# A change to a kernel

A Trainium2 kernel in Tile for eight cores. Each change is traced through the code before it is run; then its result is given, and at the end why.

## The inputs

From the reference program:

~~~python
kernel_name = 'mk_xattn_seq_d1_seqx_r4_c247e5'
~~~

The reference program's inputs, by name, type and shape, before any split over the cores:

~~~text
x: bfloat16 [64, 128, 512]
ctx_2048: bfloat16 [64, 128, 512]
L0_xattn_ln1_w: bfloat16 [512]
L0_xattn_ln1_b: bfloat16 [512]
L0_xattn_ln2_w: bfloat16 [512]
L0_xattn_ln2_b: bfloat16 [512]
L0_xattn_maa_x: bfloat16 [512]
L0_xattn_maa_w: bfloat16 [512]
L0_xattn_maa_k: bfloat16 [512]
L0_xattn_maa_v: bfloat16 [512]
L0_xattn_maa_r: bfloat16 [512]
L0_xattn_maa_g: bfloat16 [512]
L0_xattn_maa_w1: bfloat16 [512, 160]
L0_xattn_maa_w2: bfloat16 [5, 32, 512]
L0_xattn_time_decay: bfloat16 [512]
L0_xattn_decay_w1: bfloat16 [512, 64]
L0_xattn_decay_w2: bfloat16 [64, 512]
L0_xattn_faaaa: bfloat16 [32, 16, 1]
L0_xattn_Wr: bfloat16 [512, 512]
L0_xattn_Wk: bfloat16 [512, 512]
L0_xattn_Wv: bfloat16 [512, 512]
L0_xattn_Wg: bfloat16 [512, 512]
L0_xattn_Wo: bfloat16 [512, 512]
L0_xattn_gn_w: bfloat16 [512]
L0_xattn_gn_b: bfloat16 [512]
L0_xattn_fmaa_k: bfloat16 [512]
L0_xattn_fmaa_r: bfloat16 [512]
L0_xattn_fWk: bfloat16 [512, 512]
L0_xattn_fWr: bfloat16 [512, 512]
L0_xattn_fWv: bfloat16 [512, 512]
~~~

## The kernel

This version passes the check below. Parts that the changes do not touch are left out, as marked.

~~~python
import numpy as np
import concourse.tile as tile
import concourse.bass as bass
from concourse import mybir
AF = mybir.ActivationFunctionType
AL = mybir.AluOpType
BF = mybir.dt.bfloat16
F32 = mybir.dt.float32
U16 = mybir.dt.uint16
I32 = mybir.dt.int32
PRE = "L0_xattn_"
NU = 4
def input_shard_spec():
    sh = (("core_a", "core_b", "hbm"), None, None)
    return {"x": sh, "ctx_2048": sh}
def _consts():
    p = np.arange(128)
# ... lines 18 to 47 stand in the diff
    cf[:, 8:10] = -0.5
    return cb, cf
def kernel(tc, ins, outs):
    nc = tc.nc
    V, A, PO, PE = nc.vector, nc.scalar, nc.gpsimd, nc.tensor
    pe_order = lambda: tc.manual_schedule(engines={mybir.EngineType.PE})
    W = {k[len(PRE):]: v for k, v in ins.items() if k.startswith(PRE)}
    x, ctx = ins["x"], ins["ctx_2048"]
    cbn, cfn = _consts()
    NB = cbn.shape[1]
    cb_d = nc.inline_tensor(cbn)
    cf_d = nc.inline_tensor(cfn)
    def dap(h, off, ap):
        return bass.AP(h.tensor if hasattr(h, "tensor") else h, off, ap)
    from contextlib import ExitStack
# ... lines 63 to 80 stand in the diff
            xn[u] = np_.tile([128, 2, 512], BF, name="xn", tag="xn")
            nc.sync.dma_start(out=xn[u][:], in_=x[2 * u:2 * u + 2].rearrange("b p c -> p b c"))
        load_x(0)
# ... lines 84 to 94 stand in the diff
        dw1p = wp.tile([128, 4, 128], BF, name="dw1p")
        dw2p = wp.tile([128, 512], BF, name="dw2p")
        PO.memset(dw1p[:], 0.0)
        for f, nm in enumerate("wkvrg"):
            pb = 64 * (f % 2)
            nc.sync.dma_start(out=w2p[pb:pb + 32, f // 2, :], in_=W["maa_w2"][f])
            nc.sync.dma_start(out=w2p[pb + 32:pb + 33, f // 2, :], in_=dap(W["maa_" + nm], 0, [[512, 1], [1, 512]]))
        nc.sync.dma_start(out=dw1p[:, :, 0:64], in_=W["decay_w1"].rearrange("(k p) c -> p k c", p=128))
        nc.sync.dma_start(out=dw2p[0:64, :], in_=W["decay_w2"][:, :])
# ... lines 104 to 123 stand in the diff
        C = {n: (cb[:, a:b] if b <= NE else tmpc[:, a - NE:b - NE]) for n, (a, b) in off.items()}
        ident = C["id"]
        nh2 = cf[:, 8:10]
        w1p = wp.tile([128, 4, 3, 128], BF, name="w1p")
        w1x = wp.tile([128, 4, 3, 128], BF, name="w1x")
        PO.memset(w1p[:], 0.0)
        for f in range(5):
            pb = 64 * (f % 2)
            V.tensor_copy(out=w1p[:, :, f // 2, pb:pb + 32], in_=w1n[:, :, 32 * f:32 * f + 32])
# ... lines 133 to 174 stand in the diff
            gb = GB()
            fl = gb[:].rearrange("p a b -> p (a b)")
            with pe_order():
                for kt in range(4):
                    for co in range(4):
                        PE.transpose(fl[:, kt * 512 + co * 128: kt * 512 + co * 128 + 128], wnat[n][:, co, kt * 128:kt * 128 + 128], ident)
            dst = t_[:].rearrange("p a b -> p (a b)")
            if n == "fWv":
                A.activation(out=dst, in_=fl, func=AF.Copy, scale=0.5)
            elif k % 2 == 0:
                A.activation(out=dst, in_=fl, func=AF.Copy)
            else:
                V.tensor_copy(out=dst, in_=fl)
            wT[n] = t_
        def layernorm(src, tag):
            st = sp.tile([128, 2, 6], F32, name="st", tag="st")
# ... lines 191 to 202 left out
        def ln_transpose(xh, u, wn, bn, r, tag):
            gb = GB()
# ... lines 205 to 216 left out
            sx = s1.tile([128, 4, 2, 128], BF, name="sx" + tag, tag="sx" + tag)
            xsv = xs[:].rearrange("p g b t -> p (g b) t")
            V.tensor_tensor(out=sx[:].rearrange("p g b t -> p (g b) t"), in0=xsv[:, :, 1:129], in1=xsv[:, :, 2:130], op=AL.subtract)
            return xs, sx
        def proj_cm(wn, xm):
            g = G()
            f = flat(g)
            with pe_order():
                for cg in range(4):
                    for kt in range(4):
                        PE.matmul(f[:, cg * 256:cg * 256 + 256], lhsT=wT[wn][:, kt, cg * 128:cg * 128 + 128], rhs=xm[:, kt].rearrange("p b t -> p (b t)"), start=kt == 0, stop=kt == 3)
            return g
        def proj_tm(wn, xm, xres=None):
            g = G()
            with pe_order():
                for b in range(2):
                    if xres is not None:
                        PE.matmul(g[:, b, :], lhsT=ident, rhs=xres[:, b, :], start=True, stop=False)
                    for kt in range(4):
                        PE.matmul(g[:, b, :], lhsT=xm[:, kt, b, :], rhs=wT[wn][:, kt, :], start=(kt == 0 and xres is None), stop=kt == 3)
# ... lines 237 to 245 stand in the diff
            yield
            xs, sx = ln_transpose(xh, u, "ln1_w", "ln1_b", 1, "1")
            xsd = xs[:].rearrange("p g b t -> p (g b) t")[:, :, 2:130]
            yield
            g = G()
            f = flat(g)
            with pe_order():
                for tau in range(3):
                    for kt in range(4):
                        PE.matmul(f[:, tau * 256:tau * 256 + 256], lhsT=w1p[:, kt, tau, :], rhs=xs[:, kt, :, 2:130], start=kt == 0, stop=False)
                        PE.matmul(f[:, tau * 256:tau * 256 + 256], lhsT=w1x[:, kt, tau, :], rhs=sx[:, kt].rearrange("p b t -> p (b t)"), start=False, stop=kt == 3)
            tsb = s1.tile([128, 3, 256], BF, name="tsb", tag="tsb")
            A.activation(out=tsb[:].rearrange("p a b -> p (a b)"), in_=f[:, 0:768], func=AF.Tanh, bias=cf[:, 6:7])
            yield
            def mix(fi, name, add):
                g = G()
                f = flat(g)
                pb = 64 * (fi % 2)
# ... lines 264 to 270 stand in the diff
                x_ = m_
                add.tensor_tensor(out=x_[:].rearrange("p g b t -> p (g b) t"), in0=m_[:].rearrange("p g b t -> p (g b) t"), in1=xsd, op=AL.add)
                return x_
            sxw = mix(0, "w", None)
            yield
            xk = mix(1, "k", V)
            yield
            xr = mix(3, "r", PO)
            yield
            xv = mix(2, "v", V)
            yield
            xg = mix(4, "gg", PO)
            yield
            g = G()
            with pe_order():
                for kt in range(4):
                    PE.matmul(g[:, 0, 0:256], lhsT=dw1p[:, kt, :], rhs=xs[:, kt, :, 2:130], start=kt == 0, stop=False)
                    PE.matmul(g[:, 0, 0:256], lhsT=dw1p[:, kt, :], rhs=sxw[:, kt].rearrange("p b t -> p (b t)"), start=False, stop=kt == 3)
            th = T8("th", cols=256)
            A.activation(out=th[:], in_=g[:, 0, 0:256], func=AF.Tanh, bias=cf[:, 7:8])
            yield
# ... lines 292 to 329 stand in the diff
                    q_ = (cg * 2 + b) * 4
# ... lines 331 to 409 stand in the diff
            S = s1.tile([128, 4, 8, 32], BF, name="S", tag="S")
            for b in range(2):
                PO.tensor_tensor(out=S[:, 0, :, :].rearrange("p (g b) (h v) -> p g b h v", b=2, h=2)[:, :, b], in0=s0c[:, 2 * u + b].unsqueeze(2).to_broadcast([128, 4, 2, 16]),
                                 in1=C["hm"].rearrange("p (h v) -> p h v", h=2).unsqueeze(1).to_broadcast([128, 4, 2, 16]), op=AL.mult)
            for j in range(3):
                tmp = sp.tile([128, 8, 32], F32, name="stmp", tag="stmp")
# ... lines 416 to 484 stand in the diff
            g = proj_cm("Wg", xg)
            tg = T8("tg", s1)
            A.activation(out=tg[:], in_=flat(g), func=AF.Tanh, scale=0.5)
            sg = tg
            V.scalar_tensor_tensor(out=sg[:], in0=tg[:], scalar=1.0, in1=flat(g), op0=AL.add, op1=AL.mult)
            yield
# ... lines 491 to 497 stand in the diff
            A.activation(out=sq[:], in_=flat(g), func=AF.Square)
            yield
            g = G()
            with pe_order():
                for q in range(4):
                    for cg in range(4):
                        PE.matmul(g[32 * q:32 * q + 32, 0, 0:64], lhsT=C["V"][:, 32 * cg:32 * cg + 32], rhs=sq[:, q * 256 + cg * 64:q * 256 + cg * 64 + 64], start=cg == 0, stop=cg == 3)
            nv = lambda n, dt=F32: s1.tile([128, 64], dt, name=n, tag=n)
            v_, hv_, y_, a_, rb_ = nv("nv"), nv("nh"), nv("ny"), nv("na"), nv("nr", BF)
            V.tensor_scalar(out=v_[:], in0=g[:, 0, 0:64], scalar1=1e-5, scalar2=None, op0=AL.add)
            i_ = nv("ni", I32)
            V.tensor_scalar(out=i_[:], in0=v_[:].bitcast(I32), scalar1=1, scalar2=None, op0=AL.logical_shift_right)
            V.tensor_scalar(out=y_[:].bitcast(I32), in0=i_[:], scalar1=-1, scalar2=0x5f3759df, op0=AL.mult, op1=AL.add)
            V.tensor_scalar(out=hv_[:], in0=v_[:], scalar1=-0.5, scalar2=None, op0=AL.mult)
            for it in range(2):
                V.tensor_tensor(out=a_[:], in0=y_[:], in1=y_[:], op=AL.mult)
                V.tensor_tensor(out=a_[:], in0=a_[:], in1=hv_[:], op=AL.mult)
                V.scalar_tensor_tensor(out=(y_ if it == 0 else rb_)[:], in0=a_[:], scalar=1.5, in1=y_[:], op0=AL.add, op1=AL.mult)
            yield
            g = G()
            f = flat(g)
# ... lines 519 to 535 stand in the diff
                yield
            g = proj_tm("Wo", yg, xn[u])
            x2 = s1.tile([128, 2, 512], BF, name="x2", tag="x2")
            A.activation(out=x2[:].rearrange("p b c -> p (b c)"), in_=flat(g), func=AF.Copy)
            xh = layernorm(x2, "2")
            yield
# ... lines 542 to 548 stand in the diff
                        V.tensor_scalar(out=m_[:, cg], in0=sx[:, cg], scalar1=vc[nm][:, cg:cg + 1], scalar2=None, op0=AL.mult)
                else:
                    eng.tensor_tensor(out=m_[:].rearrange("p g b t -> p g (b t)"), in0=sx[:].rearrange("p g b t -> p g (b t)"), in1=vc[nm].unsqueeze(2).to_broadcast([128, 4, 256]), op=AL.mult)
                eng.tensor_tensor(out=x_[:].rearrange("p g b t -> p (g b) t"), in0=m_[:].rearrange("p g b t -> p (g b) t"), in1=xsd, op=AL.add)
                return x_
            xk2 = mix2("fmaa_k", "k2", V)
            xr2 = mix2("fmaa_r", "r2", PO)
            yield
            if u == 0:
                prep("fWk", 0)
                yield
            g = proj_cm("fWk", xk2)
            kk = s1.tile([128, 4, 2, 128], BF, name="kk", tag="kk")
            kr = g8(kk)
            A.activation(out=kr, in_=flat(g), func=AF.Relu)
            V.tensor_tensor(out=kr, in0=kr, in1=kr, op=AL.mult)
            yield
            if u == 0:
# ... lines 567 to 573 stand in the diff
                prep("fWv", 0)
                yield
# ... lines 576 to 586 stand in the diff
                    cc.wait_inc(recv, 16, acquire=[every[:]])
                nc.sync.dma_start(out=ov[:, 2 * u + bb].rearrange("r p c -> p r c"), in_=every[:])
            yield
        gens = [unit(u) for u in range(NU)]
        late_done = False
        LAG = 20
        last = -LAG
        active = []
        step = 0
        nxt = 0
        while active or nxt < NU:
            if nxt < NU and len(active) < 2 and step >= last + LAG:
                last = step
                active.append(gens[nxt])
                nxt += 1
            if step == 1:
                late_consts()
            for g_ in list(active):
                try:
                    next(g_)
                except StopIteration:
                    active.remove(g_)
            step += 1
~~~

## The check

Each version is built for the chip and then run in the instruction-level simulator with its race detector on. The run must end, and the outputs must be finite and agree with the reference within bounds. A version can fail by a data race, a semaphore race, a deadlock, NaN or inf, wrong values, a read of memory that it has not written, or a refusal by the build. The simulator fills memory that was never written with NaN and refuses most reads of bytes that still belong to an earlier tile. Tile gives a tile its slot at its first write; tiles of one tag take their slots in the order in which the code first writes them, while other ready work may be reordered; a deadlock over slots is found when the kernel is built.

## Change 1, to the kernel above

~~~diff
--- before.py
+++ after.py
@@ -18,30 +18,47 @@
     ident = np.eye(128)
     s = np.arange(128)[:, None]
     t = np.arange(128)[None, :]
-    cols = []
-    for B in (16, 8, 4, 2):
-        base = (t // B) * B
-        hi = (t % (2 * B)) >= B
-        cols.append(np.where(hi, (s >= base) & (s <= t - 1), (s >= t + 1) & (s <= base + B - 1)) * -1.0)
-    c0 = (t // 32) * 32
-    cols.append(((s >= c0) & (s <= t - 1)) * -1.0)
-    cols.append(((s >= t + 1) & (s <= c0 + 31)) * -1.0)
-    T = np.concatenate(cols, 1)
+    T = np.zeros((32, 192))
+    def col(c, rng, sign):
+        for q in rng:
+            T[q, c] += sign
+    def lev(tok, B):
+        b0 = (tok // B) * B
+        return range(b0, tok) if tok & B else range(tok + 1, b0 + B)
+    for a in range(16):
+        sb, l8 = a // 8, a % 8
+        col(a, lev(16 + a, 16), -1)
+        col(16 + a, lev(16 * sb + 8 + l8, 8), -1)
+        col(128 + a, lev(a, 16), -1)
+        col(176 + a, lev(16 * sb + l8, 8), -1)
+    for tok in range(32):
+        pz, b0 = tok % 8, tok - tok % 8
+        if pz >= 5:
+            col(32 + tok, range(b0 + 4, tok), -1)
+        elif 1 <= pz <= 3:
+            col(32 + tok, range(tok, b0 + 4), 1)
+        if 4 <= pz <= 6:
+            col(144 + tok, range(b0 + 4, tok + 1), 1)
+        elif pz <= 2:
+            col(144 + tok, range(tok + 1, b0 + 4), -1)
+        col(64 + tok, range(0, tok), -1)
+        col(96 + tok, range(tok + 1, 32), -1)
+    T = np.tile(T, (4, 1))
     D = -1.0 * ((s // 32) == np.arange(4)[None, :])
     J = np.eye(128) - ((p[:, None] // 16) == (p[None, :] // 16)) / 16.0
     V = np.concatenate([((cg * 8 + p[:, None] // 16) == np.arange(32)[None, :]) / 16.0 for cg in range(4)], 1)
     E16 = np.concatenate([(p[:, None] % 32) == (cg * 8 + p[None, :] // 16) for cg in range(4)], 1)
     hm = ((p[:, None] // 16) % 2) == (np.arange(32)[None, :] // 16)
-    ev = np.tile((np.arange(128) % 2 == 0)[None, :], (128, 1))
-    m = p[:, None] % 16
+    BO = (p[:, None] // 16) == (p[None, :] // 16)
     l = np.arange(16)[None, :]
-    m4 = ((m // 4) == (l // 4)) & (m <= l)
-    cb = np.concatenate([ident, T, D, J, V, hm, E16, ev, ~ev, m4], 1).astype(np.float32)
+    m16 = p[:, None] % 16
+    m8 = ((l // 8) == (m16 // 8)) & ((m16 % 8) < (l % 8))
+    cb = np.concatenate([ident, T, D, J, V, hm, E16, BO, m8], 1).astype(np.float32)
     cf = np.zeros((128, 12), np.float32)
     cf[:, 0] = (p // 16) % 2 == 0
     cf[:, 1] = (p // 16) % 2 == 1
     for q in range(4):
-        cf[:, 2 + q] = (p // 32 == q) * 0.5
+        cf[:, 2 + q] = (p // 32 == q) * 1.0
     cf[32, 6] = 20.0
     cf[96, 6] = 20.0
     cf[64, 7] = 20.0
@@ -63,18 +80,21 @@
     with ExitStack() as es:
         wp = es.enter_context(tc.sbuf_pool(name="wp", bufs=1))
         sp = es.enter_context(tc.sbuf_pool(name="sp", bufs=2))
+        tmp_ = es.enter_context(tc.sbuf_pool(name="tmp_", bufs=2))
         s1 = es.enter_context(tc.sbuf_pool(name="s1", bufs=1))
+        wnp = es.enter_context(tc.sbuf_pool(name="wnp", bufs=1))
         np_ = es.enter_context(tc.sbuf_pool(name="np", bufs=2))
         pp = es.enter_context(tc.psum_pool(name="pp", bufs=4))
+        dp = es.enter_context(tc.tile_pool(name="dp", bufs=2, space=bass.MemoryType.DRAM))
         def G():
             return pp.tile([128, 2, 512], F32, name="g", tag="g")
         def GB():
             return pp.tile([128, 2, 1024], BF, name="gb", tag="g")
         def flat(g):
             return g[:].rearrange("p a b -> p (a b)")
-        NE = 1188
+        NE = 612
         cb = wp.tile([128, NE], BF, name="cb")
-        tmpc = np_.tile([128, 2048], BF, name="tmpc", tag="wn")
+        tmpc = wnp.tile([128, 4096], BF, name="tmpc", tag="wn")
         cf = wp.tile([128, 12], F32, name="cf")
         xn = {}
         def load_x(u):
@@ -84,11 +104,13 @@
         PO.dma_start(out=cb[:, 0:128], in_=cb_d[:, 0:128])
         nc.sync.dma_start(out=cf[:], in_=cf_d[:, :])
         rows = wp.tile([128, 128], BF, name="rows")
-        vnames = ["ln1_w", "ln1_b", "maa_x", "ln2_w", "ln2_b", "fmaa_k", "fmaa_r", "gn_b", "faaaa"]
+        vnames = ["ln1_w", "ln1_b", "maa_x", "ln2_w", "ln2_b", "fmaa_k", "fmaa_r", "gn_b", "gn_w"]
         for i, n in enumerate(vnames):
             nc.sync.dma_start(out=rows[4 * i:4 * i + 4, :], in_=dap(W[n], 0, [[128, 4], [1, 128]]))
         for b in range(8):
             nc.scalar.dma_start(out=rows[36 + 8 * b:44 + 8 * b, :], in_=dap(ctx, 65536 * b, [[128, 8], [1, 128]]))
+        rows2 = wp.tile([16, 128], BF, name="rows2")
+        nc.scalar.dma_start(out=rows2[:].rearrange("p (r c) -> p r c", r=4), in_=dap(W["faaaa"], 0, [[32, 16], [0, 4], [1, 32]]))
         w1n = tmpc[:, 800:1440].rearrange("p (k c) -> p k c", k=4)
         nc.sync.dma_start(out=w1n, in_=W["maa_w1"].rearrange("(k p) c -> p k c", p=128))
         w2p = wp.tile([128, 3, 512], BF, name="w2p")
@@ -104,20 +126,22 @@
         nc.sync.dma_start(out=dw2p[64:65, :], in_=dap(W["time_decay"], 0, [[512, 1], [1, 512]]))
         PO.dma_start(out=cb[:, 128:NE], in_=cb_d[:, 128:NE])
         PO.dma_start(out=tmpc[:, 0:NB - NE], in_=cb_d[:, NE:NB])
-        gnwB = tmpc[:, 1440:1952]
-        nc.sync.dma_start(out=gnwB, in_=dap(W["gn_w"], 0, [[0, 128], [1, 512]]))
         wnat = {}
         for n in ("Wk", "Wr", "Wv", "Wg", "Wo", "fWk", "fWr", "fWv"):
             if n == "Wv":
                 load_x(1)
-            wnat[n] = np_.tile([128, 4, 512], BF, name="wn" + n, tag="wn")
-            nc.sync.dma_start(out=wnat[n][:], in_=W[n].rearrange("(o p) c -> p o c", p=128))
+            if n in ("Wk", "Wv", "Wo", "fWr"):
+                wpair = wnp.tile([128, 2, 4, 512], BF, name="wn" + n, tag="wn")
+                wnat[n] = wpair[:, 0]
+            else:
+                wnat[n] = wpair[:, 1]
+            nc.sync.dma_start(out=wnat[n], in_=W[n].rearrange("(o p) c -> p o c", p=128))
         s0c = wp.tile([128, 8, 4, 16], BF, name="s0c")
         for b in range(8):
             nc.sync.dma_start(out=s0c[:, b], in_=dap(ctx, 65536 * b + 1024, [[16, 128], [2048, 4], [1, 16]]))
         o = 0
         off = {}
-        for n, w in (("id", 128), ("T", 768), ("D", 4), ("J", 128), ("V", 128), ("hm", 32), ("E", 512), ("ev", 128), ("od", 128), ("m4", 16)):
+        for n, w in (("id", 128), ("T", 192), ("D", 4), ("J", 128), ("V", 128), ("hm", 32), ("E", 512), ("BO", 128), ("m8", 16)):
             off[n] = (o, o + w)
             o += w
         assert off["E"][0] == NE
@@ -133,42 +157,37 @@
         vec = wp.tile([128, 100], F32, name="vec")
         gv = GB()
         PE.transpose(gv[:, 0, 0:100], rows[0:100, :], ident[0:100, 0:100])
+        PE.transpose(gv[:, 1, 0:16], rows2[:], ident[0:16, 0:16])
         V.tensor_copy(out=vec[:], in_=gv[:, 0, 0:100])
+        us = wp.tile([128, 16], F32, name="us")
+        V.tensor_copy(out=us[:], in_=gv[:, 1, 0:16])
         vc = {n: vec[:, 4 * i:4 * i + 4] for i, n in enumerate(vnames)}
         for kt in range(4):
             V.tensor_scalar(out=w1x[:, kt], in0=w1p[:, kt], scalar1=vc["maa_x"][:, kt:kt + 1], scalar2=None, op0=AL.mult)
         gnb2 = wp.tile([128, 4], F32, name="gnb2")
         V.tensor_scalar(out=gnb2[:], in0=vc["gn_b"], scalar1=0.5, scalar2=None, op0=AL.mult)
+        gnw2 = wp.tile([128, 4], F32, name="gnw2")
+        V.tensor_scalar(out=gnw2[:], in0=vc["gn_w"], scalar1=0.5, scalar2=None, op0=AL.mult)
         cview = vec[:, 36:100].rearrange("p (b r g) -> p g b r", b=8, r=2)
-        UR = wp.tile([128, 4, 128], BF, name="UR")
-        UM = wp.tile([128, 4, 2, 128], BF, name="UM")
-        mask4 = wp.tile([128, 16, 16], U16, name="mask4")
+        BU = wp.tile([128, 16, 128], BF, name="BU")
+        mask8 = wp.tile([128, 16], U16, name="mask8")
         EQ = wp.tile([128, 4, 4, 128], BF, name="EQ")
         def late_consts():
-            for cg in range(4):
-                u_ = vc["faaaa"][:, cg:cg + 1]
-                V.scalar_tensor_tensor(out=UR[:, cg], in0=C["ev"], scalar=u_, in1=C["od"], op0=AL.mult, op1=AL.add)
-                for bb in range(2):
-                    V.scalar_tensor_tensor(out=UM[:, cg, bb], in0=C["od"], scalar=u_, in1=C["ev"], op0=AL.mult, op1=AL.add)
-            V.tensor_copy(out=mask4[:], in_=C["m4"].unsqueeze(1).to_broadcast([128, 16, 16]))
-            eg = gnwB
-            V.tensor_tensor(out=eg, in0=C["E"], in1=gnwB, op=AL.mult)
+            for st_ in range(16):
+                V.tensor_scalar(out=BU[:, st_], in0=C["BO"], scalar1=us[:, st_:st_ + 1], scalar2=None, op0=AL.mult)
+            V.tensor_copy(out=mask8[:], in_=C["m8"])
             for q in range(4):
-                V.tensor_scalar(out=EQ[:, q].rearrange("p a b -> p (a b)"), in0=eg, scalar1=cf[:, 2 + q:3 + q], scalar2=None, op0=AL.mult)
-        def zt(name, shape):
-            r = []
-            for z in range(1):
-                t_ = wp.tile(shape, BF, name=f"{name}{z}")
-                PO.memset(t_[:], 0.0)
-                r.append(t_)
-            return r
-        K8 = zt("K8", [128, 64, 2, 16])
-        K4 = zt("K4", [128, 64, 80])
-        K2 = zt("K2", [128, 64, 2, 16])
-        KZ = zt("KZ", [128, 64, 2, 16])
-        R4 = zt("R4", [128, 64, 2, 8])
-        VE = zt("VE", [128, 2, 512])
-        VO = zt("VO", [128, 2, 512])
+                V.tensor_scalar(out=EQ[:, q].rearrange("p a b -> p (a b)"), in0=C["E"], scalar1=cf[:, 2 + q:3 + q], scalar2=None, op0=AL.mult)
+        Kp = wp.tile([128, 5, 8, 16, 32], BF, name="Kp")
+        V.memset(Kp[:], 0.0)
+        Vbd = wp.tile([128, 2, 8, 512], BF, name="Vbd")
+        PO.memset(Vbd[:], 0.0)
+        Sbd = wp.tile([128, 32, 4, 32], BF, name="Sbd")
+        PO.memset(Sbd[:], 0.0)
+        Asb = wp.tile([128, 32, 64], BF, name="Asb")
+        PO.memset(Asb[:], 0.0)
+        E = wp.tile([128, 208, 32], BF, name="E")
+        PO.memset(E[:, 176:208], 0.0)
         wT = {}
         def prep(n, k):
             t_ = wp.tile([128, 4, 512], BF, name="T" + n)
@@ -237,9 +256,10 @@
             return g
         def T8(name, pool=None, cols=1024):
             return (pool or sp).tile([128, cols], BF, name=name, tag=name)
+        gj = lambda a: a.rearrange("p (g j t) -> p g j t", j=4, g=8)
+        perm = lambda a: a.rearrange("p (j g t) -> p g j t", j=4, g=8)
         g8 = lambda t_: t_[:].rearrange("p g b t -> p (g b t)")
         def unit(u):
-            z = 0
             if u >= 2:
                 load_x(u)
             xh = layernorm(xn[u], "1")
@@ -264,7 +284,7 @@
                 with pe_order():
                     for cg in range(4):
                         PE.matmul(f[:, cg * 256:cg * 256 + 256], lhsT=w2p[pb:pb + 33, fi // 2, cg * 128:cg * 128 + 128], rhs=tsb[pb:pb + 33, fi // 2, :], start=True, stop=True)
-                m_ = s1.tile([128, 4, 2, 128], BF, name="m" + name, tag="m" + name)
+                m_ = sx if name == "gg" else s1.tile([128, 4, 2, 128], BF, name="m" + name, tag="m" + name)
                 V.tensor_tensor(out=g8(m_), in0=f, in1=g8(sx), op=AL.mult)
                 if add is None:
                     return m_
@@ -292,38 +312,39 @@
             g = G()
             for b in range(2):
                 PE.matmul(g[:, b, :], lhsT=th[0:65, b * 128:b * 128 + 128], rhs=dw2p[0:65, :], start=True, stop=True)
-            eww0 = T8("eww0", s1)
-            A.activation(out=eww0[:], in_=flat(g), func=AF.Exp)
-            eww = T8("eww",s1)
-            V.tensor_scalar(out=eww[:], in0=eww0[:], scalar1=1e4, scalar2=None, op0=AL.min)
+            eww = T8("eww", s1)
+            A.activation(out=eww[:], in_=flat(g), func=AF.Exp)
+            V.tensor_scalar(out=eww[:], in0=eww[:], scalar1=25.0, scalar2=None, op0=AL.min)
             yield
             if u == 0:
                 prep("Wk", 1)
                 yield
-            g = proj_cm("Wk", xk)
-            kb = T8("kb", s1)
-            A.activation(out=kb[:], in_=flat(g), func=AF.Copy)
-            kh = [T8("ke", s1), T8("ko", s1)]
-            for h in range(2):
-                V.tensor_scalar(out=kh[h][:], in0=kb[:], scalar1=cf[:, h:h + 1], scalar2=None, op0=AL.mult)
-            yield
-            E = s1.tile([128, 6, 8, 128], BF, name="E", tag="E")
+            def tok_to_chunk(wn, xm, name, out):
+                g = proj_tm(wn, xm)
+                tm = tmp_.tile([128, 32, 32], BF, name=name, tag="tm")
+                for b in range(2):
+                    A.activation(out=tm[:].rearrange("p (cg b i) c -> p b cg (i c)", cg=4, b=2)[:, b], in_=g[:, b, :].rearrange("p (cg c) -> p cg c", cg=4), func=AF.Copy)
+                V.transpose(out=out.rearrange("p t x -> p x t"), in_=tm[:])
+            kT = s1.tile([128, 32, 32], BF, name="kT", tag="kT")
+            tok_to_chunk("Wk", xk, "ktm", kT[:])
+            yield
             Dsb = sp.tile([128, 32], F32, name="Dsb", tag="Dsb")
-            for cg in range(4):
+            for Gx in range(8):
+                cg, b = Gx // 2, Gx % 2
                 g = G()
-                for b in range(2):
-                    PE.matmul(g[:, b, :], lhsT=eww[:, b * 512 + cg * 128:b * 512 + cg * 128 + 128], rhs=C["T"][:, 0:512], start=True, stop=True)
-                A.activation(out=E[:, 0:4, 2 * cg:2 * cg + 2, :].rearrange("p l g t -> p g l t"), in_=g[:].rearrange("p b (l t) -> p b l t", l=4), func=AF.Exp)
-                if cg % 2 == 1:
+                with pe_order():
+                    for i in range(4):
+                        for j in range(4):
+                            c_ = b * 512 + cg * 128 + i * 32
+                            PE.matmul(g[32 * j:32 * j + 32, i // 2, (i % 2) * 192:(i % 2) * 192 + 192], lhsT=eww[32 * j:32 * j + 32, c_:c_ + 32], rhs=C["T"][32 * j:32 * j + 32, :], start=True, stop=True)
+                for a in range(2):
+                    gin = g[:, a, 0:384].rearrange("p (i c) -> p i c", i=2)
+                    x0 = Gx * 4 + 2 * a
+                    A.activation(out=E[:, 0:176, x0:x0 + 2].rearrange("p t x -> p x t"), in_=gin[:, :, 0:176], func=AF.Exp)
+                for i in range(4):
+                    A.activation(out=E[:, 176:208, Gx * 4 + i].rearrange("p (s t) -> p s t", s=2)[:, :, 0:8], in_=g[:, i // 2, (i % 2) * 192 + 176:(i % 2) * 192 + 192].rearrange("p (s t) -> p s t", s=2), func=AF.Exp)
+                if cg % 2 == 1 and b == 1:
                     yield
-            for cp in range(2):
-                g = G()
-                for c2 in range(2):
-                    cg = 2 * cp + c2
-                    for b in range(2):
-                        PE.matmul(g[:, c2, b * 256:b * 256 + 256], lhsT=eww[:, b * 512 + cg * 128:b * 512 + cg * 128 + 128], rhs=C["T"][:, 512:768], start=True, stop=True)
-                A.activation(out=E[:, 4:6, 4 * cp:4 * cp + 4, :].rearrange("p l g t -> p g l t"), in_=g[:].rearrange("p a (b l t) -> p (a b) l t", b=2, l=2), func=AF.Exp)
-            yield
             g = G()
             for cg in range(4):
                 for b in range(2):
@@ -331,79 +352,62 @@
                     PE.matmul(g[:, 0, q_:q_ + 4], lhsT=eww[:, b * 512 + cg * 128:b * 512 + cg * 128 + 128], rhs=C["D"], start=True, stop=True)
             A.activation(out=Dsb[:], in_=g[:, 0, 0:32], func=AF.Exp)
             yield
-            Ef = [E[:, lv].rearrange("p g t -> p (g t)") for lv in range(6)]
-            K16 = s1.tile([128, 32, 2, 16], BF, name="K16", tag="K16")
-            KF = s1.tile([128, 64, 2, 16], BF, name="KF", tag="KF")
-            UMf = UM[:].rearrange("p g b t -> p (g b t)")
-            for h in range(2):
-                k_ = kh[h][:]
-                r32 = lambda a: a.rearrange("p (x c) -> p x c", c=32)
-                r16 = lambda a: a.rearrange("p (x c) -> p x c", c=16)
-                r8 = lambda a: a.rearrange("p (x c) -> p x c", c=8)
-                r44 = lambda a: a.rearrange("p (x q r) -> p x q r", q=4, r=4)
-                V.tensor_tensor(out=K16[:, :, h, :], in0=r32(k_)[:, :, 0:16], in1=r32(Ef[0])[:, :, 0:16], op=AL.mult)
-                V.tensor_tensor(out=K8[z][:, :, h, 0:8], in0=r16(k_)[:, :, 0:8], in1=r16(Ef[1])[:, :, 0:8], op=AL.mult)
-                V.tensor_tensor(out=K4[z][:].rearrange("p x (a c) -> p (x a) c", c=40)[:, :, 16 * h:16 * h + 4], in0=r8(k_)[:, :, 0:4], in1=r8(Ef[2])[:, :, 0:4], op=AL.mult)
-                V.tensor_tensor(out=K2[z][:, :, h, :].rearrange("p x (q r) -> p x q r", q=4)[:, :, :, 0:2], in0=r44(k_)[:, :, :, 0:2], in1=r44(Ef[3])[:, :, :, 0:2], op=AL.mult)
-                PO.tensor_tensor(out=KF[:, :, h, :], in0=r16(k_), in1=r16(UMf), op=AL.mult)
-                V.tensor_copy(out=KZ[z][:, :, h, :].rearrange("p x (q r) -> p x q r", q=4)[:, :, :, 2:4], in_=KF[:, :, h, :].rearrange("p x (q r) -> p x q r", q=4)[:, :, :, 2:4])
-            kt_ = kb
-            V.tensor_tensor(out=kt_[:], in0=kb[:], in1=Ef[5], op=AL.mult)
-            yield
-            if u == 0:
-                prep("Wr", 0)
-                yield
-            g = proj_cm("Wr", xr)
-            rb = T8("rb", s1)
-            A.activation(out=rb[:], in_=flat(g), func=AF.Copy)
-            R16 = T8("R16", s1, 512)
-            R8 = T8("R8", s1, 512)
-            R2 = T8("R2", s1, 512)
-            RP = T8("RP", s1)
-            RS = rb
-            V.tensor_tensor(out=r16(R16[:]), in0=r32(rb[:])[:, :, 16:32], in1=r32(Ef[0])[:, :, 16:32], op=AL.mult)
-            V.tensor_tensor(out=r8(R8[:]), in0=r16(rb[:])[:, :, 8:16], in1=r16(Ef[1])[:, :, 8:16], op=AL.mult)
-            V.tensor_tensor(out=R4[z][:].rearrange("p x a c -> p (x a) c")[:, :, 4:8], in0=r8(rb[:])[:, :, 4:8], in1=r8(Ef[2])[:, :, 4:8], op=AL.mult)
-            V.tensor_tensor(out=R2[:].rearrange("p (x r) -> p x r", r=2), in0=rb[:].rearrange("p (x r) -> p x r", r=4)[:, :, 2:4], in1=Ef[3].rearrange("p (x r) -> p x r", r=4)[:, :, 2:4], op=AL.mult)
-            gbt = lambda a: a.rearrange("p (g b t) -> p g b t", g=4, b=2)
-            PO.tensor_tensor(out=gbt(RP[:]), in0=gbt(rb[:]), in1=UR[:].unsqueeze(2).to_broadcast([128, 4, 2, 128]), op=AL.mult)
-            V.tensor_tensor(out=RS[:], in0=rb[:], in1=Ef[4], op=AL.mult)
-            yield
-            if u == 0:
-                prep("Wv", 1)
-                yield
-            g = proj_tm("Wv", xv)
-            vn = s1.tile([128, 2, 512], BF, name="vn", tag="vn")
-            A.activation(out=vn[:].rearrange("p b c -> p (b c)"), in_=flat(g), func=AF.Copy)
-            vsp = [VE[z], VO[z]]
-            for h in range(2):
-                hv = lambda t_: t_[:].rearrange("p b c -> p (b c)").rearrange("p (x h v) -> p x h v", h=2, v=16)[:, :, h, :]
-                PO.tensor_copy(out=hv(vsp[h]), in_=hv(vn))
-            vbd = s1.tile([128, 2, 2, 512], BF, name="vbd", tag="vbd")
+            fx = lambda a: a.rearrange("p t x -> p (t x)")
+            V.tensor_tensor(out=fx(E[:, 128:144]), in0=fx(E[:, 128:144]), in1=fx(kT[:, 0:16]), op=AL.mult)
+            e_ = E[:, 144:176].rearrange("p t x -> p (t x)")
+            V.tensor_tensor(out=e_, in0=e_, in1=fx(kT[:]), op=AL.mult)
+            s8 = lambda a, o_: a.rearrange("p (s t) x -> p s (t x)", s=2)[:, :, o_ * 256:o_ * 256 + 256]
+            e_ = s8(E[:, 176:208], 0)
+            V.tensor_tensor(out=e_, in0=e_, in1=s8(kT[:], 0), op=AL.mult)
             for j in range(4):
                 for h in range(2):
-                    for s in range(2):
-                        nc.sync.dma_start(out=vbd[32 * j + 16 * h:32 * j + 16 * h + 16, s], in_=vsp[h][32 * j + 16 * s:32 * j + 16 * s + 16])
-            yield
-            gb = GB()
-            with pe_order():
+                    q0 = 32 * j + 16 * h
+                    nc.sync.dma_start(out=Kp[q0:q0 + 16, :, j * 2 + h].rearrange("p g t x -> p g (t x)"), in_=E[q0:q0 + 16, 128:208].rearrange("p (g t) x -> p g (t x)", g=5))
+            e_ = fx(E[:, 96:128])
+            V.tensor_tensor(out=e_, in0=e_, in1=fx(kT[:]), op=AL.mult)
+            ktT = tmp_.tile([128, 32, 32], BF, name="ktT", tag="tm")
+            V.transpose(out=ktT[:], in_=E[:, 96:128].rearrange("p t x -> p x t"))
+            yield
+            if u == 0:
+                prep("Wr", 0)
+                yield
+            rT = s1.tile([128, 32, 32], BF, name="rT", tag="rT")
+            tok_to_chunk("Wr", xr, "rtm", rT[:])
+            V.tensor_tensor(out=fx(E[:, 0:16]), in0=fx(E[:, 0:16]), in1=fx(rT[:, 16:32]), op=AL.mult)
+            e_ = E[:, 16:32].rearrange("p (s t) x -> p s (t x)", s=2)
+            V.tensor_tensor(out=e_, in0=e_, in1=s8(rT[:], 1), op=AL.mult)
+            e_ = E[:, 32:96].rearrange("p (k t) x -> p k (t x)", k=2)
+            V.tensor_tensor(out=e_, in0=e_, in1=fx(rT[:]).unsqueeze(1).to_broadcast([128, 2, 1024]), op=AL.mult)
+            V.tensor_tensor(out=fx(rT[:]), in0=fx(rT[:]), in1=fx(kT[:]), op=AL.mult)
+            yield
+            if u == 0:
+                prep("Wv", 1)
+                yield
+            g = proj_tm("Wv", xv)
+            vn = s1.tile([128, 2, 16, 32], BF, name="vn", tag="vn")
+            for h in range(2):
                 for b in range(2):
-                    for cg in range(4):
-                        PE.transpose(gb[:, 0, b * 512 + cg * 128:b * 512 + cg * 128 + 128], kt_[:, (cg * 2 + b) * 128:(cg * 2 + b) * 128 + 128], ident)
-            ktT = T8("ktT", s1)
-            V.tensor_copy(out=ktT[:], in_=gb[:, 0, :])
+                    A.activation(out=vn[:, h].rearrange("p v (cg b i) -> p b cg i v", cg=4, b=2)[:, b].rearrange("p cg i v -> p cg i v"), in_=g[:, b, :].rearrange("p (cg i h v) -> p h cg i v", cg=4, i=4, h=2)[:, h], func=AF.Copy)
+            vd = dp.tile([128, 2, 512], BF, name="vd", tag="vd")
+            nc.sync.dma_start(out=vd[:], in_=vn[:].rearrange("p h v x -> p h (v x)"))
+            for j in range(4):
+                for h in range(2):
+                    q0 = 32 * j + 16 * h
+                    nc.sync.dma_start(out=Vbd[q0:q0 + 16, :, j * 2 + h, :], in_=vd[32 * j:32 * j + 32, h].rearrange("(s m) c -> m s c", s=2))
+            vT = s1.tile([128, 32, 32], BF, name="vT", tag="vT")
+            V.transpose(out=vT[:], in_=vn[:].rearrange("p h v x -> p x (h v)"))
             yield
             g = G()
             g2 = G()
-            with pe_order():
-                for j in range(3):
-                    for cg in range(4):
-                        for b in range(2):
-                            for i in range(4):
-                                c_ = b * 512 + cg * 128 + 32 * i
-                                PE.matmul((g if j < 2 else g2)[32 * i:32 * i + 32, j % 2, (cg * 2 + b) * 32:(cg * 2 + b) * 32 + 32],
-                                          lhsT=ktT[32 * j:32 * j + 32, c_:c_ + 32], rhs=vn[32 * j:32 * j + 32, b, c_ - b * 512:c_ - b * 512 + 32], start=True, stop=True)
-            kv = s1.tile([128, 3, 8, 32], F32, name="kv", tag="kv")
+            vhv = vn[:].rearrange("p h v x -> p (h v) x")
+            with pe_order():
+                for Gx in range(8):
+                    for j in range(3):
+                        for i in range(4):
+                            x_ = Gx * 4 + i
+                            PE.matmul((g if j < 2 else g2)[32 * i:32 * i + 32, j % 2, Gx * 32:Gx * 32 + 32],
+                                      lhsT=ktT[32 * j:32 * j + 32, x_, :], rhs=vhv[32 * j:32 * j + 32, :, x_], start=True, stop=True)
+            kv = s1.tile([128, 3, 8, 32], BF, name="kv", tag="kv")
             hmB = C["hm"].unsqueeze(1).to_broadcast([128, 8, 32])
             for j in range(3):
                 V.tensor_tensor(out=kv[:, j], in0=(g if j < 2 else g2)[:, j % 2, 0:256].rearrange("p (x v) -> p x v", v=32), in1=hmB, op=AL.mult)
@@ -416,69 +420,49 @@
                 dj = Dsb[:].rearrange("p (x j) -> p x j", j=4)[:, :, j]
                 PO.tensor_tensor(out=tmp[:], in0=S[:, j], in1=dj.unsqueeze(2).to_broadcast([128, 8, 32]), op=AL.mult)
                 PO.tensor_tensor(out=S[:, j + 1], in0=tmp[:], in1=kv[:, j], op=AL.add)
-            yield
-            Asb = s1.tile([128, 2, 4, 256], BF, name="Asb", tag="Asb")
-            for b in range(2):
-                for ip in range(2):
-                    g = G()
-                    with pe_order():
-                        for cg in range(4):
-                            Gx = cg * 2 + b
-                            for i2 in range(2):
-                                i = 2 * ip + i2
-                                sl = slice(32 * i, 32 * i + 32)
-                                for j in range(4):
-                                    o_ = g[32 * j:32 * j + 32, i2, :]
-                                    mm = lambda a, c, lh, rh, st=False: PE.matmul(o_[:, a:c], lhsT=lh, rhs=rh, start=st, stop=True, skip_group_check=True)
-                                    bs = cg * 48
-                                    mm(bs + 16, bs + 32, K16[sl, Gx * 4 + j].rearrange("p h m -> p (h m)"), R16[sl, (Gx * 4 + j) * 16:(Gx * 4 + j) * 16 + 16], st=cg == 0)
-                                    for s in range(2):
-                                        x_ = Gx * 8 + j * 2 + s
-                                        lb = bs + 32 * s
-                                        mm(lb + 8, lb + 16, K8[z][sl, x_].rearrange("p h m -> p (h m)"), R8[sl, x_ * 8:x_ * 8 + 8])
-                                        mm(lb, lb + 8, K4[z][sl, x_, 0:32], R4[z][sl, x_, 0, :])
-                                        mm(lb + 12, lb + 16, K4[z][sl, x_, 32:64], R4[z][sl, x_, 1, 4:8])
-                                        p2 = 192 + cg * 32 + s * 16
-                                        ov = o_[:, p2:p2 + 16].rearrange("p (q r) -> p q r", r=4)
-                                        rv = RP[sl, x_ * 16:x_ * 16 + 16].rearrange("p (q r) -> p q r", r=4)
-                                        PE.matmul(ov[:, :, 0:2], lhsT=KF[sl, x_].rearrange("p h m -> p (h m)"), rhs=rv[:, :, 0:2], start=False, stop=True, skip_group_check=True)
-                                        PE.matmul(ov[:, :, 2:4], lhsT=KZ[z][sl, x_].rearrange("p h m -> p (h m)"), rhs=rv[:, :, 2:4], start=False, stop=True, skip_group_check=True)
-                                        PE.matmul(ov[:, :, 2:4], lhsT=K2[z][sl, x_].rearrange("p h m -> p (h m)"), rhs=R2[sl, x_ * 8:x_ * 8 + 8].rearrange("p (q r) -> p q r", r=2), start=False, stop=True, skip_group_check=True)
-                    dst = Asb[:, b, 2 * ip:2 * ip + 2, :]
-                    A.activation(out=dst.rearrange("p i (c l) -> p i c l", l=64)[:, :, :, 0:48], in_=g[:, :, 0:192].rearrange("p i (c l) -> p i c l", l=48), func=AF.Copy)
-                    V.copy_predicated(out=dst.rearrange("p i (x l) -> p i x l", l=32)[:, :, :, 0:16], mask=mask4[:].rearrange("p (i x) l -> p i x l", i=2), data=g[:, :, 192:320].rearrange("p i (x l) -> p i x l", l=16))
-                    yield
+            sd = dp.tile([32, 32, 4, 32], BF, name="sd", tag="sd")
+            for i in range(4):
+                nc.sync.dma_start(out=sd[:, :, i, :], in_=S[32 * i:32 * i + 32].rearrange("p j g v -> p (j g) v"))
+            for j in range(4):
+                nc.sync.dma_start(out=Sbd[32 * j:32 * j + 32, :, j, :], in_=sd[:, 8 * j:8 * j + 8].rearrange("c g i v -> c (g i) v"))
+            yield
+            g = G()
+            with pe_order():
+                for cg in range(4):
+                    for i in range(4):
+                        sel = lambda a: a.rearrange("p (b z) t -> p b z t", b=2)
+                        o_ = g[:, cg // 2, (cg % 2) * 256:(cg % 2) * 256 + 256].rearrange("p (b z t) -> p b z t", b=2, z=4)[:, :, i]
+                        r_ = rT[:, :, cg * 8:cg * 8 + 8].rearrange("p t (b z) -> p b z t", b=2)[:, :, i]
+                        PE.matmul(o_, lhsT=BU[:, cg * 4 + i, :], rhs=r_, start=True, stop=True)
+            yd = vT[:].rearrange("p x t -> p (x t)")
+            V.tensor_tensor(out=yd, in0=flat(g), in1=yd, op=AL.mult)
+            yield
+            ph = G()
+            pl = G()
+            kl = lambda g_, x_: Kp[:, g_].rearrange("p s m x -> p (s m) x")[:, :, x_]
+            with pe_order():
+                for x_ in range(32):
+                    PE.matmul(pl[:, 0, x_ * 16:x_ * 16 + 16], lhsT=kl(0, x_), rhs=E[:, 0:16, x_], start=True, stop=True)
+                    for sb in range(2):
+                        PE.matmul(pl[:, 1, x_ * 16 + sb * 8:x_ * 16 + sb * 8 + 8], lhsT=kl(3 + sb, x_), rhs=E[:, 16 + 8 * sb:24 + 8 * sb, x_], start=True, stop=True)
+                        c_ = x_ * 32 + sb * 16
+                        PE.matmul(ph[:, c_ // 512, c_ % 512:c_ % 512 + 16], lhsT=kl(1 + sb, x_), rhs=E[:, 32 + 16 * sb:48 + 16 * sb, x_], start=True, stop=True)
+            A.activation(out=Asb[:, :, 16:32], in_=pl[:, 0, :].rearrange("p (x l) -> p x l", l=16), func=AF.Copy)
+            A64 = Asb[:].rearrange("p x (s l) -> p (x s) l", s=2)
+            A.activation(out=A64[:, :, 8:16], in_=pl[:, 1, :].rearrange("p (x l) -> p x l", l=8), func=AF.Copy)
+            V.copy_predicated(out=A64[:, :, 0:16], mask=mask8[:].unsqueeze(1).to_broadcast([128, 64, 16]), data=flat(ph).rearrange("p (x l) -> p x l", l=16))
+            yield
             yo = G()
             with pe_order():
-                for j in range(4):
-                    for cg in range(4):
-                        for b in range(2):
-                            Gx = cg * 2 + b
-                            for i in range(4):
-                                sl = slice(32 * i, 32 * i + 32)
-                                c_ = (j // 2) * 256 + Gx * 32
-                                PE.matmul(yo[sl, j % 2, c_:c_ + 32], lhsT=S[sl, j, Gx, :], rhs=RS[sl, Gx * 128 + 32 * j:Gx * 128 + 32 * j + 32], start=True, stop=True)
+                for x_ in range(32):
+                    vl = lambda s_: Vbd[:, s_].rearrange("p s (v x) -> p (s v) x", x=32)[:, :, x_]
+                    o_ = yo[:, x_ // 16, (x_ % 16) * 32:(x_ % 16) * 32 + 32]
+                    PE.matmul(o_, lhsT=vl(0), rhs=Asb[:, x_, 0:32], start=True, stop=False, skip_group_check=True)
+                    PE.matmul(o_[:, 16:32], lhsT=vl(1), rhs=Asb[:, x_, 32:48], start=False, stop=False, skip_group_check=True)
+                    PE.matmul(o_, lhsT=Sbd[:, x_].rearrange("p s v -> p (s v)"), rhs=E[:, 64:96, x_], start=False, stop=True, skip_group_check=True)
             yb = T8("yb", s1)
             A.activation(out=yb[:], in_=flat(yo), func=AF.Copy)
             yield
-            ya = T8("ya", s1)
-            for j2 in range(2):
-                av = G()
-                with pe_order():
-                    for cg in range(4):
-                        for b in range(2):
-                            Gx = cg * 2 + b
-                            for i in range(4):
-                                so = slice(32 * i, 32 * i + 32)
-                                for jb in range(2):
-                                    j = 2 * j2 + jb
-                                    sj = slice(32 * j, 32 * j + 32)
-                                    c_ = Gx * 32
-                                    vc_ = slice(cg * 128 + 32 * i, cg * 128 + 32 * i + 32)
-                                    PE.matmul(av[so, jb, c_:c_ + 32], lhsT=vbd[sj, 0, b, vc_], rhs=Asb[sj, b, i, cg * 64:cg * 64 + 32], start=True, stop=False, skip_group_check=True)
-                                    PE.matmul(av[so, jb, c_ + 16:c_ + 32], lhsT=vbd[sj, 1, b, vc_], rhs=Asb[sj, b, i, cg * 64 + 32:cg * 64 + 48], start=False, stop=True, skip_group_check=True)
-                A.activation(out=ya[:].rearrange("p (jb j2 c) -> p j2 jb c", j2=2, jb=2)[:, j2], in_=av[:, :, 0:256], func=AF.Copy)
-                yield
             if u == 0:
                 prep("Wg", 0)
                 yield
@@ -491,7 +475,7 @@
             g = G()
             for h in range(2):
                 PE.matmul(g[:, h, :], lhsT=C["J"], rhs=yb[:, 512 * h:512 * h + 512], start=True, stop=False)
-                PE.matmul(g[:, h, :], lhsT=C["J"], rhs=ya[:, 512 * h:512 * h + 512], start=False, stop=True)
+                PE.matmul(g[:, h, :], lhsT=C["J"], rhs=yd[:, 512 * h:512 * h + 512], start=False, stop=True)
             yc = T8("yc", s1)
             A.activation(out=yc[:], in_=flat(g), func=AF.Copy)
             sq = T8("sq", s1)
@@ -519,17 +503,20 @@
             for q in range(4):
                 for cg in range(4):
                     PE.matmul(f[:, q * 256 + cg * 64:q * 256 + cg * 64 + 64], lhsT=EQ[:, q, cg, :], rhs=rb_[:], start=True, stop=True)
-            t1 = yc
-            V.tensor_tensor(out=t1[:], in0=f, in1=yc[:], op=AL.mult)
-            t2 = t1
+            t1 = s1.tile([128, 4, 8, 32], BF, name="t1", tag="sq")
+            pig = lambda a: a.rearrange("p (g i l) -> p i g l", g=8, i=4)
+            V.tensor_tensor(out=t1[:], in0=pig(f), in1=pig(yc[:]), op=AL.mult)
+            yd_ = dp.tile([128, 4, 256], BF, name="ydr", tag="ydr")
+            nc.sync.dma_start(out=yd_[:], in_=t1[:].rearrange("p i g l -> p i (g l)"))
+            t2 = T8("yb", s1)
+            for i in range(4):
+                nc.sync.dma_start(out=t2[32 * i:32 * i + 32].rearrange("p (j c) -> p j c", j=4), in_=yd_[:, i].rearrange("(j v) c -> v j c", j=4))
+            yield
             for cg in range(4):
                 v4 = lambda t_: t_[:].rearrange("p (q g c) -> p q g c", g=4, c=64)[:, :, cg, :]
-                V.tensor_scalar(out=v4(t2), in0=v4(t1), scalar1=gnb2[:, cg:cg + 1], scalar2=None, op0=AL.add)
+                V.tensor_scalar(out=v4(t2), in0=v4(t2), scalar1=gnw2[:, cg:cg + 1], scalar2=gnb2[:, cg:cg + 1], op0=AL.mult, op1=AL.add)
             yg = s1.tile([128, 4, 2, 128], BF, name="yg", tag="yg")
-            for jb in range(2):
-                vi = t2[:].rearrange("p (jb j2 x l) -> p jb x j2 l", jb=2, j2=2, l=32)[:, jb]
-                vo = lambda a: a.rearrange("p (x j2 jb l) -> p jb x j2 l", j2=2, jb=2, l=32)[:, jb]
-                V.tensor_tensor(out=vo(g8(yg)), in0=vi, in1=vo(sg[:]), op=AL.mult)
+            V.tensor_tensor(out=gj(g8(yg)), in0=perm(t2[:]), in1=gj(sg[:]), op=AL.mult)
             yield
             if u == 0:
                 prep("Wo", 1)
@@ -542,7 +529,7 @@
             xs, sx = ln_transpose(xh, u, "ln2_w", "ln2_b", 0, "2")
             xsd = xs[:].rearrange("p g b t -> p (g b) t")[:, :, 2:130]
             def mix2(nm, name, eng):
-                m_ = s1.tile([128, 4, 2, 128], BF, name="m" + name, tag="m" + name)
+                m_ = sx if name == "r2" else s1.tile([128, 4, 2, 128], BF, name="m" + name, tag="m" + name)
                 x_ = m_
                 if eng is V:
                     for cg in range(4):
@@ -567,7 +554,7 @@
                 prep("fWr", 1)
                 yield
             g = proj_tm("fWr", xr2)
-            thr = T8("thr", s1)
+            thr = T8("tg", s1)
             A.activation(out=thr[:], in_=flat(g), func=AF.Tanh, scale=0.5)
             yield
             if u == 0:
@@ -576,11 +563,11 @@
             g = proj_tm("fWv", kk)
             ff = thr
             V.scalar_tensor_tensor(out=ff[:], in0=thr[:], scalar=1.0, in1=flat(g), op0=AL.add, op1=AL.mult)
-            mine = T8("mine")
+            mine = T8("mine", s1)
             V.tensor_tensor(out=mine[:], in0=ff[:], in1=x2[:].rearrange("p b c -> p (b c)"), op=AL.add)
             ov = outs[0].rearrange("(r b) p c -> r b p c", r=8)
             for bb in range(2):
-                every = s1.tile([128, 8, 512], BF, name="every", tag="every")
+                every = wnp.tile([128, 8, 512], BF, name="every", tag="wn")
                 with tc.collective(replica_groups=[list(range(8))], shared_outs=[every[:]], sems=1) as cc:
                     (recv,) = cc.sems
                     cc.remote_dma_broadcast_einops(every[:], mine[:, bb * 512:bb * 512 + 512], remote_sem=recv, repeat="R p f -> S p R f")
~~~

### Trace

1. Hunks in order.
- Constants: `T` becomes 128x192, `ev/od/m4` give way to `BO/m8`, `cf[:, 2+q]` becomes 1.0.
- Pools: `tmp_`, `wnp` (bufs=1) and DRAM `dp` are added; `NE` = 612; `tmpc` is 4096 wide with tag "wn".
- Rows: `gn_w` replaces `faaaa` in `vnames`; `rows2` is new.
- Weights: `wpair` holds two weights in one "wn" slot.
- Persistent tiles: `BU`, `mask8`, `Kp`, `Vbd`, `Sbd`, `Asb`, `E`, `us`, `gnw2`; the old zeroed tiles go.
- `mix`: `m_ = sx if name == "gg"`.
- Attention body: rewritten over `E`, `kT`, `rT`, `vn`, `vT`, `Kp`, `Vbd`, `Sbd`, `Asb`, with PSUM tiles `ph`, `pl`, `yo`.
- Norm tail: `yd` replaces `ya`, `t1` takes tag "sq", `t2` takes tag "yb", and a yield is added.
- `mix2`: `m_ = sx` for "r2"; `thr` takes tag "tg"; `mine` moves to `s1`; `every` takes tag "wn".

2. Constant offsets. 128+192+4+128+128+32 = 612 = `NE`, so `assert off["E"][0] == NE` holds. `NB` = 612+512+128+16 = 1268, and `tmpc[:, 0:656]` ends below `w1n` at 800. Closed.

3. Decay columns. Columns 32..63 and 144..175 meet at position 4 of each block of 8. For s=5, t=7 the exponents are -(4..6) and +(4..5), leaving -(6), which is right. For s=2, t=3 they are +(3) and -(3), leaving 0, also right. One factor reaches at most exp(75), which fits bf16. The products that could overflow have s at a later position in its block of 8 than t has in its own, and `m8` leaves those out of `copy_predicated`. Closed for the copied entries.

4. Row tiles in one bank. The `E` matmuls use `eww[32*j...]` into `g[32*j...]`, so different row tiles write different quadrants. The `kv` matmuls put each j in its own bank (`(g if j < 2 else g2)`, `j % 2`). The Trainium skill's PSUM page places the measured collision at bank x quadrant, so neither case shares one.

5. Accumulation in `yo`. For each x_, the first matmul has start=True over 32 columns, and the next two add on the same columns before the next x_ clears the bank's bits. No group stays open across a clear. Closed.

6. First writes of padded memory. `E[:, 176:208]` is memset and only t 0..7 of each half is rewritten. `Kp`, `Vbd`, `Sbd` and `Asb` are memset whole. `us` comes from `rows2` through `gv[:, 1, 0:16]`. All have writers before their reads.

7. Space. Removed items come to about 111,200 bytes per partition (including E 12288, K4 10240, `every` 8192, the old two-buffer "wn" 8192). Added items come to about 111,500 (`Kp` 40960, `Vbd` 16384, `E` 13312, `Sbd` 8192, "wn" 8192). Growth is a few hundred bytes; the full total cannot be formed from the printed lines.

8. "wn" with one slot. Does `Wk` wait for something that needs `Wk`? `tmpc` is last read in `late_consts()`, at step 1, which needs only constants and `rows2`. The pairs are then freed in prep order, and `every` of unit 0 follows `prep("fWv", 0)`. No cycle.

9. Shared persistent tiles across units need the step numbers. Segments of unit 0 (segment n runs in step n):
- layernorm 0, ln_transpose 1, tsb 2, mixes 3..7, th 8, eww 9, prep Wk 10, kT 11;
- E 12 and 13, Dsb 14, Kp 15, prep Wr 16, rT 17, prep Wv 18, vn/Vbd 19, S/Sbd 20;
- yd 21, Asb 22, yo 23, prep Wg 24, Wg 25.

Unit 1 starts at step 20 (`LAG = 20`) and writes `E` first at step 31, after unit 0's last read at 23. `E`, `Kp`, `Vbd`, `Sbd` and `Asb` are safe.

10. The same table for slot lifetimes. `sx = s1.tile(..., tag="sx" + tag)` has one slot, tag "sx1" here. Before the change its last use was the mixes, segment 7. Now `m_ = sx if name == "gg"` makes `xg` that very tile, and `g = proj_cm("Wg", xg)` reads it in unit 0's segment 25, so the slot cannot be released before step 25. Unit 1's `ln_transpose`, its segment 1, writes its own `sx1` at step 21. Is the wait only a delay?

11. Following the wait. At step 22, unit 1 runs the tsb matmuls with `rhs=sx[:, kt]...`, which need the new `sx1`. `tsb` follows from those matmuls. At step 23, unit 1's `mix(0, "w", None)` takes a fresh `G()` whose first write is a matmul with `rhs=tsb[pb:pb + 33, ...]`.

Tag "g" has four slots, and its tiles are first written in code order. Unit 0's GB of `prep("Wg", 0)` (step 24) and the `g` of `proj_cm("Wg", xg)` (step 25) come after unit 1's step-23 tile. Neither can be first-written until that tile is.

12. The cycle: unit 1 `sx1` waits for unit 0's Wg matmul to read `xg`. That matmul writes a "g" tile that comes after unit 1's mix "w" tile. That tile waits for `tsb`, which waits for unit 1's `sx1`. Does other ready work break it? Reordering can move independent instructions, but not first writes within tag "g", and extra free PSUM slots do not change that order. Before the change `xg` had its own tag "mgg", which unit 1 would write only at step 27, after step 25, so the loop did not exist.

13. Other aliases. `r2` in `sx2`: unit 0 reads it at fWr, step 36, and unit 1 writes `sx2` at about step 47. `thr` on "tg": unit 0 at step 36, unit 1's `tg` at 41. `t1` on "sq" and `t2` on "yb" follow the last reads of their predecessors. Unit 2's `sx1` is written at step 41; unit 1's Wg read is also in step 41, but unit 1 is earlier in `active`. Only the unit 0 to unit 1 pair closes a loop, because unit 0's three extra prep yields (Wk, Wr, Wv) plus the Wg prep delay its Wg to step 25.

14. Weighing. The arithmetic, constants and first writes traced hold up. That `V.transpose` accepts the strided 3-D views is not settled by the Trainium skill. The slot cycle through "sx1" and "g" follows from code order on every schedule and is met when the kernel is built. The forecast is a deadlock over slots.

Verdict before the run: it deadlocks (chance of passing: 10 in 100).

### Result

The version deadlocked.

~~~text
concourse.bass_interp.DeadlockException: Deadlock detected!
Tile xn_2350 (needed by I-2351, InstDMACopy from kernel.py::102) is waiting for a slot of tag 'xn' (without tag= or offset=, a tile's tag is its name) of pool 'np' (bufs=2); all of that tag's slots are held by xn_122, xn_169.
Tile xs2_2599 (needed by I-2600, InstTensorCopy from kernel.py::229) is waiting for a slot of tag 'xs2' (without tag= or offset=, a tile's tag is its name) of pool 's1' (bufs=1); all of that tag's slots are held by xs2_1608.
Tile xs1_2400 (needed by I-2401, InstTensorCopy from kernel.py::229) is waiting for a slot of tag 'xs1' (without tag= or offset=, a tile's tag is its name) of pool 's1' (bufs=1); all of that tag's slots are held by xs1_920.
Tile wnWo_174 (needed by I-175, InstDMACopy from kernel.py::138) is waiting for a slot of tag 'wn' of pool 'wnp' (bufs=1); all of that tag's slots are held by wnWv_171.
Tile sx1_926 (needed by I-927, InstTensorTensor from kernel.py::238) is waiting for a slot of tag 'sx1' (without tag= or offset=, a tile's tag is its name) of pool 's1' (bufs=1); all of that tag's slots are held by sx1_277.
Tile S_3114 (needed by I-3115, InstTensorTensor from kernel.py::416) is waiting for a slot of tag 'S' (without tag= or offset=, a tile's tag is its name) of pool 's1' (bufs=1); all of that tag's slots are held by S_2010.
If the tiles on a line above must be live at the same time, raise bufs= for their tag or give some of them another tag.
Core 0, ins I-178, InstDMACopy from kernel.py::138 deadlocked waiting for instruction I-175, InstDMACopy from kernel.py::138 to start in instruction I-178
Core 0, ins I-179, InstDMACopy from kernel.py::138 deadlocked waiting for instruction I-175, InstDMACopy from kernel.py::138 to start in instruction I-179
Core 0, ins I-1100, InstMatmult from kernel.py::276 deadlocked waiting for instruction I-927, InstTensorTensor from kernel.py::238 to complete in instruction I-1100
[cut]
~~~

## Trying a fix

Steps 10 to 12 found this fault. In the cut message, `sx1_926` at I-927 waits for the slot held by `sx1_277`, and matmul I-1100 waits for I-927. A repair must put unit 0's `Wg` read before unit 1's `sx1`; a start offset of 25 does so without another tile.

~~~diff
--- before.py
+++ after.py
@@ -577,5 +577,5 @@
         gens = [unit(u) for u in range(NU)]
         late_done = False
-        LAG = 20
+        LAG = 25
         last = -LAG
         active = []
~~~

Unit 1 now writes `sx1` at step 26, after unit 0's `Wg` read at 25. Unit 1 reads its own `xg` at step 46 and unit 2 writes `sx1` at 51, so later pairs are ordered too. Shared tiles get longer gaps and SBUF does not grow, whereas a separate `xg` tile would need 2048 bytes per partition. The remaining risk is a numeric fault or a race in the rewritten attention that the build error hid. Chance of passing: 62 in 100.

The patched version produced NaN or inf.

~~~text
concourse.bass_interp.WorkerFailure: Worker process crashed during simulation: 3 (exit code 1), 6 (exit code 1), 8 (exit code 1)
Worker 3 raised bass_rust.NonfiniteError: g_3156 has 2 nonfinite elements, 0.00152587890625%
(The other workers' errors are in this exception's `raised`, and on stderr.)
~~~

### A second try, on top of the first

The slot fault is gone, and a numeric one it hid now shows: `g_3156` holds 2 nonfinite elements. Its number follows `S_3114` closely, so it is likely `ph`. Step 3 left out the discarded products. Column 32+tok adds tokens 1 to 3 at position 1, and column 144+tok adds 4 to 6 at position 6. For s=6, t=1 their product reaches exp(6*25) = exp(150), past fp32's limit near exp(88). `mask8` drops it only after the matmul has written it to PSUM, where the check refuses it. The clamp `25.0` permits this. A repair can bound the six-token sum: with 12 it is 72. Masking cannot act before the matmul, and the factored layout stays. The other decay columns used in products have only non-positive exponents, so `pl` and `yo` are safe.

~~~diff
--- before.py
+++ after.py
@@ -315,5 +315,5 @@
             eww = T8("eww", s1)
             A.activation(out=eww[:], in_=flat(g), func=AF.Exp)
-            V.tensor_scalar(out=eww[:], in0=eww[:], scalar1=25.0, scalar2=None, op0=AL.min)
+            V.tensor_scalar(out=eww[:], in0=eww[:], scalar1=12.0, scalar2=None, op0=AL.min)
             yield
             if u == 0:
~~~

Every product in `ph` is now at most exp(72), about 2e31, times a sum of `k` and `r` products, which leaves a factor above a million below fp32's limit. A token whose true decay is stronger is treated as exp(-12), about 6e-6, far below bf16 resolution beside ordinary terms. The new risk is a reference sensitive to such tokens, or a race or value fault that the crash hid. Chance of passing: 77 in 100.

The patched version passed the check.

The run confirms both edits together; the patched version was not run on a chip. It cures the fault for the check, giving up five steps of overlap; `LAG = 24` would also order the reads. "A repair must put unit 0's `Wg` read before" is too strong: `xg` in its own tag would do, if SBUF has room. The clamp edit gives up decays stronger than exp(-12), and since the mask already kept the overflowed entries from the output, it serves only to satisfy the check on finite values. "Step 3 left out the discarded products" is false: step 3 named them and relied on `m8` to drop them. That `g_3156` is `ph` stays likely.

## Why change 1 failed

For the slots, the check's rule decides together with the code order: a one-slot tile is free only after its last read, and that read cannot run if work that must come first waits for the slot. The first writes of tag "g" put unit 0's Wg work behind unit 1's matmuls. Before the change `xg` had its own tag.

For the numbers, a value that a mask discards is still computed, and the check refuses it if it is not finite. Before the change every entry of `T` was zero or -1.0, so each exponential was at most 1 and no product of two could overflow. The change splits the decay at the middle of a block of 8, which gives both factors positive exponents. `copy_predicated` takes only the masked entries, so by the printed lines the overflowed ones did not reach the output.

On a chip. The build stops while the instructions are being ordered, so no program exists and nothing reaches a chip.

The trace in hindsight. Steps 9 to 11 decided the first fault, and their segments 24 and 25 and steps 21 to 23 hold on a recount. The last sentence of step 12 is false: its step 25 belongs to the changed code. Before the change the yields put unit 0's Wg read in segment 31, so unit 1's "mgg" write at step 27 came before that read. There was no loop, because none of unit 1's matmuls in between reads `xg`.

Step 12 closed the loop through tag "g"; the printed message does not name that tag. Step 8's remark on "wn" stands, since the next pair waits only because Wg is never prepared.

Step 3 bounded each factor at exp(75) and closed only the copied entries. It named the products that could overflow and relied on the mask, and it missed that the check looks at them before the mask acts. Step 14's sentence that the arithmetic holds up is therefore too wide. The second run failed on nonfinite values, and the patched version, with the bound at exp(72), passed.

To carry over. When a change makes a long-lived value reuse a one-slot tile in a kernel that interleaves units, count the yields to its last read and compare that step with the next unit's first write of the tag. If the read comes later, follow the engine order and the shared tags to see whether it can still run. Where a product is split into factors with positive exponents, bound the entries that a mask discards as well as those it keeps.
